# A change to a kernel

A Trainium2 kernel in raw Bass. Each change is traced through the code before it is run; then its result is given, and at the end why.

## The kernel

This version passes the check below. Parts that the changes do not touch are left out, as marked.

~~~python
from contextlib import ExitStack
import numpy as np
import concourse.bass as bass
from concourse import mybir
def gnn_layer(nc, x, src, dst, edge_attr, wm000, wm011, wm101, wm110, lm0, lm1,
              wu000, wu011, wu101, wu110, lu0, lu1, out):
    f32, i32 = mybir.dt.float32, mybir.dt.int32
    ALU, ACT, AX = mybir.AluOpType, mybir.ActivationFunctionType, mybir.AxisListType
    N, D = x.shape
    E = src.shape[0]
    M0, M1 = lm0.shape[0], lm1.shape[0]
    V = 3 * M1
    P = 128
    NB = 25
    B = N // NB
    assert B * NB == N and B <= P and M0 + V == D
    EC = -(-E // P)
    TAIL = E - (P - 1) * EC
    assert 0 < TAIL <= EC
    SC = 17
    NSC = EC // SC
    assert NSC * SC == EC
    REC = 6
    GT = 4
    GE = GT * P
    NG = (E - NB) // GE + NB
    NSLOT = 4
    NT = NG * GT
    DUMP = P * NT
    NPAD = P * EC - E
    GH, GD, GR, GV = 0, D, 2 * D, 2 * D + 3 * M0
    GW = GV + M1
    HALF = GW // 2
    NCH = -(-GW // P)
    GREST = GW - (NCH - 1) * P
    MAGIC = 12582912.0
    FAN_M = M0 + M1
# ... lines 38 to 40 left out
    C0 = M0 * M0 // P
    C1 = M1 * M1 // P
    NC = C0 + C1
    TQ = 4
    NQ = NC // TQ
    VP = 16
    h_dram = nc.dram_tensor("h_dram", (N, D), f32, kind="Internal").ap()
    rec_dram = nc.dram_tensor("rec_dram", (P * NT + NPAD, REC), f32, kind="Internal").ap()
    ctx = ExitStack()
    with ctx:
        def sb(name, shape, dt=f32):
            return ctx.enter_context(nc.sbuf_tensor(name, shape, dt))
        def sem(name):
            return ctx.enter_context(nc.semaphore(name))
        h_sb = sb("h_sb", [B, NB, D])
        hx_sb = sb("hx_sb", [B, NB, D])
        G = sb("G", [P, NB, 2, HALF])
        ident = sb("ident", [P, P])
        Wm = sb("Wm", [P, NCH, D])
        W0 = sb("W0", [P, NC, M0])
        W011 = sb("W011", [M0, M1, M1])
        W101 = sb("W101", [M0, M1, M1])
        L0 = sb("L0", [M0, M0])
        L1 = sb("L1", [V, V])
# ... lines 65 to 71 left out
        HB = (NB + 1) // 2
        ZB = -(-NT * REC // GW)
        early = ExitStack()
        def eb(name, shape, dt=f32):
            return early.enter_context(nc.sbuf_tensor(name, shape, dt))
# ... lines 77 to 90 left out
        stage = eb("stage", [P, 2, SC, REC])
        stage_row = eb("stage_row", [P, 2, SC], i32)
        mv = eb("mv", [B, 4, NB])
        big = early.enter_context(nc.sbuf_tensor("one_hot_blocks", [P, NB + 1, EC], f32))
        scan = early.enter_context(nc.sbuf_tensor("running_places", [P, HB, EC], f32))
        cps = early.enter_context(nc.psum_tensor("count_prefix", [P, 2, NB + 1], f32))
        with early, nc.Block() as block:
            @block.sync
            def _(sp):
                sp.wait_ge(s["edge_memset"], 3)
                for tile, dram in ((src_i, src), (dst_i, dst)):
                    sp.dma_start(tile[0:P - 1, :], dram[0:(P - 1) * EC].rearrange("(p t) -> p t", t=EC)
                                 ).then_inc(s["edges_loaded"], 16)
                    sp.dma_start(tile[P - 1:P, 0:TAIL], dram[(P - 1) * EC:E].rearrange("(p t) -> p t", p=1)
                                 ).then_inc(s["edges_loaded"], 16)
                sp.dma_start(ea[0:P - 1, :, :], edge_attr[0:(P - 1) * EC, :].rearrange("(p t) c -> p t c", t=EC)
                             ).then_inc(s["attrs_loaded"], 16)
                sp.dma_start(ea[P - 1:P, 0:TAIL, :], edge_attr[(P - 1) * EC:E, :].rearrange("(p t) c -> p t c", p=1)
                             ).then_inc(s["attrs_loaded"], 16)
                sp.dma_start(hx_sb[:, :, :], x.rearrange("(b p) f -> p b f", p=B)).then_inc(s["nodes_loaded"], 16)
                sp.wait_ge(s["consts_made"], 1)
                sp.dma_start(rec_dram[0:P * NT, :].rearrange("(p t) c -> p (t c)", p=P),
                             G[:, 0:ZB, :, :].rearrange("p b i f -> p (b i f)")[:, 0:NT * REC]
                             ).then_inc(s["zero_sent"], 16)
                sp.wait_ge(s["weights_zeroed"], 2)
                wl = s["weights_loaded"]
                def rows(r0, n, c0, w):
                    done = 0
                    while done < n:
                        c, p = divmod(r0 + done, P)
                        m = min(n - done, P - p)
                        sp.dma_start(Wm[p:p + m, c, c0:c0 + w.shape[1]], w[done:done + m, :]).then_inc(wl, 16)
                        done += m
                        loads.append(1)
                pass
                rows(GH, M0, 0, lm0)
                rows(GD, M0, 0, wm000[:, 0, :])
                rows(GV, M1, 0, wm110[:, 0, :])
                for k in range(3):
                    rows(GH + M0 + k * M1, M1, M0 + k * M1, lm1)
                    rows(GD + M0 + k * M1, M1, M0 + k * M1, wm101[:, 0, :])
                    rows(GR + k * M0, M0, M0 + k * M1, wm011[:, 0, :])
                    sp.dma_start(L1[k * M1:(k + 1) * M1, k * M1:(k + 1) * M1], lu1).then_inc(wl, 16)
                sp.dma_start(L0[:, :], lu0).then_inc(wl, 16)
                sp.dma_start(W0[:, 0:C0, :], wu000.rearrange("u v w -> (u v) w").rearrange("(c p) w -> p c w", p=P)
                             ).then_inc(wl, 16)
                sp.dma_start(W0[:, C0:NC, :], wu110.rearrange("u v w -> (u v) w").rearrange("(c p) w -> p c w", p=P)
                             ).then_inc(wl, 16)
                sp.dma_start(W011[:, :, :], wu011).then_inc(wl, 16)
                sp.dma_start(W101[:, :, :], wu101.rearrange("u v w -> v u w")).then_inc(wl, 16)
                n_weights.append(len(loads) + 3 + 5)
                sp.wait_ge(s["h_ready"], 2)
                sp.dma_start(h_dram.rearrange("(b p) f -> p b f", p=B), h_sb[:, :, :]).then_inc(s["h_stored"], 16)
                sp.wait_ge(s["h_stored"], 16)
            @block.gpsimd
            def _(pool):
                pool.memset(src_i[96:P, TAIL:EC], N).then_inc(s["edge_memset"], 1)
                pool.memset(dst_i[96:P, TAIL:EC], 0).then_inc(s["edge_memset"], 1)
                pool.memset(ea[96:P, TAIL:EC, :], 0.0).then_inc(s["edge_memset"], 1)
                pool.wait_ge(s["edge_memset"], 3)
                pool.memset(G[:, 0:ZB, :, :], 0.0).then_inc(s["consts_made"], 1)
                pool.memset(ones[:, :], 1.0).then_inc(s["consts_made"], 1)
                pool.memset(lower[:, :], 0.0).then_inc(s["consts_made"], 1)
                pool.memset(ident[:, :], 0.0).then_inc(s["consts_made"], 1)
                pool.wait_ge(s["consts_made"], 4)
                pool.affine_select(out=lower[:, :], in_=lower[:, :], compare_op=ALU.is_ge, fill=1.0,
                                   base=0, pattern=[[-1, P]], channel_multiplier=1).then_inc(s["consts_made"], 1)
                pool.affine_select(out=ident[:, :], in_=ident[:, :], compare_op=ALU.not_equal, fill=1.0,
                                   base=0, pattern=[[-1, P]], channel_multiplier=1).then_inc(s["consts_made"], 1)
                pool.iota(gidx[:, :], pattern=[[1, NG]], base=0, channel_multiplier=0,
                          allow_small_or_imprecise_dtypes=True).then_inc(s["consts_made"], 1)
                pool.wait_ge(s["consts_made"], 7)
                pool.memset(Wm[:, :, :], 0.0).then_inc(s["weights_zeroed"], 1)
                pool.memset(L1[:, :], 0.0).then_inc(s["weights_zeroed"], 1)
                pool.memset(G[:, ZB:NB, :, :], 0.0).then_inc(s["G_zeroed"], 1)
                pool.wait_ge(s["zero_sent"], 16)
                def step(t, slot):
                    pool.wait_ge(s[f"staged{slot}"], 4 * (t // 2 + 1))
                    for j in range(SC):
                        pool.indirect_dma_start(rec_dram, bass.IndirectOffsetOnAxis(ap=stage_row[:, slot, j:j + 1], axis=0),
                                                stage[:, slot, j, :], None).then_inc(s[f"scattered{slot}"], 16)
                with pool.Fori(0, NSC // 2) as i:
                    for slot in range(2):
                        pool.wait_ge(s[f"staged{slot}"], 4 * i + 4)
                        pool.sem_inc(s["scatters_begun"], 1)
                        for j in range(SC):
                            pool.indirect_dma_start(
                                rec_dram, bass.IndirectOffsetOnAxis(ap=stage_row[:, slot, j:j + 1], axis=0),
                                stage[:, slot, j, :], None).then_inc(s[f"scattered{slot}"], 16)
                for t in range(NSC // 2 * 2, NSC):
                    step(t, t % 2)
                pool.wait_ge(s["scattered0"], 16 * SC * ((NSC + 1) // 2))
                pool.wait_ge(s["scattered1"], 16 * SC * (NSC // 2))
            @block.tensor
            def _(pe):
                pe.wait_ge(s["consts_made"], 7)
                pe.wait_ge(s["counts_ready"], 1)
                pe.matmul(cps[:, 0, :], lower[:, :], cnt[:, :], start=True, stop=True)
                pe.matmul(cps[:, 1, :], ones[:, :], cnt[:, :], start=True, stop=True).then_inc(s["prefix_ready"], 1)
# ... lines 190 to 194 left out
                def step(c0, slot, value):
                    act.wait_ge(s[f"scattered{slot}"], value) if value is not None else None
                    cols = bass.ds(c0, SC)
                    act.activation(stage_row[:, slot, :], row_f[:, cols], ACT.Copy).then_inc(s[f"staged{slot}"], 1)
                    act.activation(stage[:, slot, :, 0], local[:, cols], ACT.Copy).then_inc(s[f"staged{slot}"], 1)
                    act.activation(stage[:, slot, :, 1].bitcast(i32), dst_i[:, cols], ACT.Copy
                                   ).then_inc(s[f"staged{slot}"], 1)
                    act.activation(stage[:, slot, :, 2:6], ea[:, cols, :], ACT.Copy).then_inc(s[f"staged{slot}"], 1)
# ... lines 203 to 208 left out
                def scaled(ap, c):
                    act.activation(ap, ap, ACT.Copy, scale=float(c)).then_inc(ws, 1)
# ... lines 211 to 315 left out
        rec = sums.enter_context(nc.sbuf_tensor("rec", [P, NSLOT, GT, REC], f32))
        Z = sums.enter_context(nc.sbuf_tensor("Z", [P, NSLOT, GT, GW], f32))
        O = sums.enter_context(nc.sbuf_tensor("O", [P, NSLOT, GT, B], f32))
        rv = sums.enter_context(nc.sbuf_tensor("rv", [P, 2, GT, 3, M1], f32))
        rs = sums.enter_context(nc.sbuf_tensor("rs", [P, 2, GT, M1], f32))
        nodes = sums.enter_context(nc.sbuf_tensor("node_numbers", [P, B], f32))
        gp = sums.enter_context(nc.psum_tensor("G_part", [P, 2, 2, 512], f32))
# ... lines 323 to 327 left out
        LOOPS, LEFT = divmod(NG, NSLOT)
        rec_rows = rec_dram[0:P * NT, :].rearrange("(p t) c -> p t c", p=P)
        def groups(eng, body):
            with eng.Fori(0, LOOPS) as i:
                for slot in range(NSLOT):
# ... lines 333 to 335 left out
        with sums, nc.Block() as block:
            @block.sync
            def _(sp):
                def load(g, turn, slot):
                    sp.wait_ge(q["G_part_ready"], g + 1)
                    sp.dma_start(rec[:, slot, :, :], rec_rows[:, bass.ds(g * GT, GT), :]).then_inc(rec_in[slot], 16)
                groups(sp, load)
            @block.gpsimd
            def _(pool):
                pool.iota(nodes[:, :], pattern=[[1, B]], base=1, channel_multiplier=0,
                          allow_small_or_imprecise_dtypes=True).then_inc(q["numbers_made"], 1)
                def gather(g, turn, slot):
                    pool.wait_ge(q["G_part_ready"], g + 1)
                    pool.wait_ge(rec_in[slot], turn * 16 + 16)
                    pool.sem_inc(q["gathers_begun"], 1)
                    for j in range(GT):
                        pool.indirect_dma_start(
                            Z[:, slot, j, 0:D], None, h_dram,
                            bass.IndirectOffsetOnAxis(ap=rec[:, slot, j, 1:2].bitcast(i32), axis=0)
                        ).then_inc(gathered[slot], 16)
                groups(pool, gather)
            @block.scalar
            def _(act):
                def dist(g, turn, slot):
                    act.wait_ge(gathered[slot], turn * (16 * GT) + 16 * GT)
                    for j in range(GT):
                        act.activation(Z[:, slot, j, GD:GD + D], Z[:, slot, j, GH:GH + D], ACT.Copy,
                                       scale=rec[:, slot, j, 5:6]).then_inc(q["dist_products"], 1)
                groups(act, dist)
            @block.tensor
            def _(pe):
                pe.sem_inc(q["G_part_ready"], NSLOT)
                def product(g, turn, slot):
                    pe.wait_ge(q["products"], 3 * g + 3)
                    pe.wait_ge(q["dist_products"], GT * g + GT)
                    pe.wait_ge(q["G_added"], g + 1)
                    for j in range(GT):
                        for i in range(2):
                            last = pe.matmul(gp[0:B, slot % 2, i, 0:HALF], O[:, slot, j, :],
                                             Z[:, slot, j, i * HALF:(i + 1) * HALF], start=j == 0, stop=j == GT - 1)
                    last.then_inc(q["G_part_ready"], 1)
                groups(pe, product)
            @block.vector
            def _(dve):
                dve.sem_inc(q["G_added"], 2)
                dve.wait_ge(q["numbers_made"], 1)
                def add(g, slot, at):
                    dve.wait_ge(q["G_part_ready"], g + 1 + NSLOT)
                    dve.wait_ge(q["G_added"], g + 2)
                    dve.tensor_tensor(G[0:B, bass.ds(at, 1), :, :], G[0:B, bass.ds(at, 1), :, :],
                                      gp[0:B, slot % 2:slot % 2 + 1, :, 0:HALF], ALU.add).then_inc(q["G_added"], 1)
                def products(g, turn, slot):
                    c = rec[:, slot, :, :]
                    zs = Z[:, slot, :, :]
                    h = slot % 2
                    dve.wait_ge(rec_in[slot], turn * 16 + 16)
                    dve.wait_ge(q["G_part_ready"], g + 1)
                    dve.tensor_tensor(O[:, slot, :, :], nodes[:, None, :].broadcast_to([P, GT, B]),
                                      c[:, :, 0:1].broadcast_to([P, GT, B]), ALU.is_equal).then_inc(q["products"], 1)
                    dve.wait_ge(gathered[slot], turn * (16 * GT) + 16 * GT)
                    dve.tensor_tensor(rv[:, h, :, :, :], zs[:, :, M0:D].rearrange("p j (k u) -> p j k u", k=3),
                                      c[:, :, 2:5].unsqueeze(3).broadcast_to([P, GT, 3, M1]), ALU.mult
# ... lines 398 to 424 left out
        def ub(name, shape):
            return up.enter_context(nc.sbuf_tensor(name, shape, f32))
        Gs = ub("Gs", [B, 2, GW])
        hs = ub("hs", [B, 2, D])
        GT_ = ub("GT", [P, 2, NCH, B])
        h0T = ub("h0T", [M0, 2, B])
        h1T = ub("h1T", [V, 2, B])
        a_sb = ub("agg", [B, 2, D])
        a0T = ub("a0T", [M0, 2, B])
        C = ub("C", [B, 2, 3, 2 * M1])
        pairs = ub("pairs", [B, 2, NC * P])
        q3 = ub("q3", [B, 3, M1 * M1])
        PT = ub("PT", [P, 2, TQ, B])
        prod = ub("prod", [B, 3, 2 * M1, M1])
        vsum = ub("vsum", [B, 2, 3, M1])
        o1 = ub("o1", [B, 2, V])
        res = ub("res", [B, 2, D])
        psA = up.enter_context(nc.psum_tensor("psA", [P, 512], f32))
        psO = up.enter_context(nc.psum_tensor("psO", [P, 512], f32))
        psT = up.enter_context(nc.psum_tensor("psT", [P, 4, 512], f32))
        psP = up.enter_context(nc.psum_tensor("psP", [P, 2, 512], f32))
        u = {n: sem(n) for n in (
            "block_staged", "staged_free", "trA", "evacA", "C_ready", "T_ready", "T_free",
            "pairs_v", "pairs_p", "p_step", "chunks_tr", "chunks_out", "pt_free", "O_ready", "O_free",
            "prod_done", "vsum_done", "o1_done", "res_done", "store_free", "a_transposes_begun")}
        stored = [sem("stored0"), sem("stored1")]
        def blocks(eng, body):
            with eng.Fori(0, NB // 2) as i:
                for slot in range(2):
                    body(i * 2 + slot, i, slot)
            for b in range(NB // 2 * 2, NB):
                body(b, NB // 2, b % 2)
        out_v = out.rearrange("(b p) f -> p b f", p=B)
        with up, nc.Block() as block:
            @block.scalar
            def _(act):
                act.sem_inc(u["evacA"], 1)
                act.sem_inc(u["chunks_out"], 2)
                def step(b, turn, slot):
                    act.wait_ge(u["staged_free"], b + 1)
                    act.activation(Gs[:, slot, :], G[0:B, bass.ds(b, 1), :, :].rearrange("p b i f -> p (b i f)"),
                                   ACT.Copy).then_inc(u["block_staged"], 1)
                    act.activation(hs[:, slot, :], h_sb[:, bass.ds(b, 1), :].rearrange("p b f -> p (b f)"),
                                   ACT.Copy).then_inc(u["block_staged"], 1)
                    act.wait_ge(u["trA"], 4 * b + 1)
                    act.activation(GT_[:, slot, 0:4, :], psA[:, 0:4 * B].rearrange("p (c n) -> p c n", c=4), ACT.Copy
                                   ).then_inc(u["evacA"], 1)
                    act.wait_ge(u["trA"], 4 * b + 2)
                    act.activation(GT_[0:GREST, slot, 4, :], psA[0:GREST, 0:B], ACT.Copy).then_inc(u["evacA"], 1)
                    act.activation(h0T[:, slot, :], psA[0:M0, B:2 * B], ACT.Copy).then_inc(u["evacA"], 1)
                    act.activation(h1T[:, slot, :], psA[0:V, 2 * B:3 * B], ACT.Copy).then_inc(u["evacA"], 1)
                    act.wait_ge(u["trA"], 4 * b + 3)
                    act.activation(a_sb[:, slot, :], psA[0:B, 0:D], ACT.Copy).then_inc(u["evacA"], 1)
                    act.activation(C[:, slot, :, 0:M1], psA[0:B, M0:D].rearrange("p (k u) -> p k u", k=3), ACT.Copy
                                   ).then_inc(u["evacA"], 1)
                    act.activation(C[:, slot, :, M1:2 * M1], hs[:, slot, M0:D].rearrange("p (k u) -> p k u", k=3),
                                   ACT.Copy).then_inc(u["evacA"], 1)
                    act.wait_ge(u["trA"], 4 * b + 4)
                    act.activation(a0T[:, slot, :], psA[0:M0, 0:B], ACT.Copy).then_inc(u["evacA"], 1)
                    for c in range(NQ):
                        act.wait_ge(u["chunks_tr"], b * NQ + c + 1)
                        act.wait_ge(u["pt_free"], b * NQ + c + 1)
                        act.activation(PT[:, c % 2, :, :], psP[:, c % 2, 0:TQ * B].rearrange("p (c n) -> p c n", c=TQ),
                                       ACT.Copy).then_inc(u["chunks_out"], 1)
                blocks(act, step)
            NEV = 8
            @block.tensor
            def _(pe):
                pe.sem_inc(u["staged_free"], 2)
                pe.sem_inc(u["pt_free"], 2)
                def step(b, turn, slot):
                    idn = ident[0:B, 0:B]
                    pe.wait_ge(u["block_staged"], 2 * b + 2)
                    pe.wait_ge(u["evacA"], NEV * b + 1)
                    for c in range(4):
                        last = pe.transpose(psA[:, c * B:(c + 1) * B], Gs[:, slot, c * P:(c + 1) * P], idn)
                    last.then_inc(u["trA"], 1)
                    pe.wait_ge(u["evacA"], NEV * b + 2)
                    pe.transpose(psA[0:GREST, 0:B], Gs[:, slot, 4 * P:GW], idn)
                    pe.transpose(psA[0:M0, B:2 * B], hs[:, slot, 0:M0], idn)
                    pe.transpose(psA[0:V, 2 * B:3 * B], hs[:, slot, M0:D], idn).then_inc(u["trA"], 1)
                    pe.wait_ge(u["evacA"], NEV * b + 5)
                    for c in range(NCH):
                        k = P if c < NCH - 1 else GREST
                        last = pe.matmul(psA[0:B, 0:D], GT_[0:k, slot, c, :], Wm[0:k, c, :],
                                         start=c == 0, stop=c == NCH - 1)
                    last.then_inc(u["trA"], 1)
                    pe.wait_ge(u["evacA"], NEV * b + 8)
                    pe.sem_inc(u["a_transposes_begun"], 1)
                    pe.transpose(psA[0:M0, 0:B], a_sb[:, slot, 0:M0], idn).then_inc(u["trA"], 1)
                    pe.wait_ge(u["T_free"], b + 1)
                    for i in range(2):
                        pe.matmul(psT[0:B, i, :], h0T[:, slot, :], W011[:, i * 16:(i + 1) * 16, :].rearrange("p v w -> p (v w)"),
                                  start=True, stop=True)
                    pe.wait_ge(u["evacA"], NEV * b + 9)
                    for i in range(2):
                        last = pe.matmul(psT[0:B, 2 + i, :], a0T[:, slot, :],
                                         W101[:, i * 16:(i + 1) * 16, :].rearrange("p v w -> p (v w)"), start=True, stop=True)
                    last.then_inc(u["T_ready"], 1)
                    pe.wait_ge(u["O_free"], b + 1)
                    pe.matmul(psO[0:B, M0:D], h1T[:, slot, :], L1[:, :], start=True, stop=True)
                    pe.matmul(psO[0:B, 0:M0], h0T[:, slot, :], L0[:, :], start=True, stop=False)
                    for c in range(NQ + 1):
                        if c < NQ:
                            if c == 0:
                                pe.wait_ge(u["pairs_v"], b + 1)
                                pe.wait_ge(u["pairs_p"], 2 * b + 3)
                            pe.wait_ge(u["chunks_out"], b * NQ + c + 1)
# ... lines 533 to 536 left out
                            last.then_inc(u["chunks_tr"], 1)
                        if c > 0:
                            e = c - 1
                            pe.wait_ge(u["chunks_out"], b * NQ + e + 3)
                            for m in range(TQ):
                                ch = e * TQ + m
                                last = pe.matmul(psO[0:B, 0:M0], PT[:, e % 2, m, :], W0[:, ch, :],
                                                 start=False, stop=ch == NC - 1)
                            last.then_inc(u["pt_free"], 1)
                    pe.wait_ge(u["pt_free"], b * NQ + NQ + 2)
                    pe.sem_inc(u["O_ready"], 1)
                    pe.sem_inc(u["staged_free"], 1)
                blocks(pe, step)
            @block.gpsimd
            def _(pool):
                pool.sem_inc(u["pairs_p"], 1)
                def step(b, turn, slot):
                    pool.wait_ge(u["evacA"], NEV * b + 8)
                    pool.wait_ge(u["staged_free"], b + 1)
                    a, h = a_sb[:, slot, :], hs[:, slot, :]
                    pool.wait_ge(u["pairs_p"], 2 * b + 1)
                    for k in range(3):
                        lo = M0 + k * M1
                        pool.tensor_tensor(q3[:, k, :].rearrange("p (u v) -> p u v", v=M1),
                                           h[:, lo:lo + M1].unsqueeze(2).broadcast_to([B, M1, M1]),
                                           a[:, None, lo:lo + M1].broadcast_to([B, M1, M1]), ALU.mult
                                           ).then_inc(u["p_step"], 1)
                    dst = pairs[:, slot, C0 * P:NC * P]
                    pool.wait_ge(u["p_step"], 4 * b + 3)
                    pool.tensor_tensor(q3[:, 0, :], q3[:, 0, :], q3[:, 1, :], ALU.add
                                       ).then_inc(u["p_step"], 1)
                    pool.wait_ge(u["p_step"], 4 * b + 4)
                    pool.tensor_tensor(dst, q3[:, 0, :], q3[:, 2, :], ALU.add).then_inc(u["pairs_p"], 1)
                    pool.tensor_tensor(pairs[:, slot, (M0 - VP) * M0:M0 * M0].rearrange("p (u v) -> p u v", v=M0),
                                       h[:, M0 - VP:M0].unsqueeze(2).broadcast_to([B, VP, M0]),
                                       a[:, None, 0:M0].broadcast_to([B, VP, M0]), ALU.mult
                                       ).then_inc(u["pairs_p"], 1)
                blocks(pool, step)
            @block.vector
            def _(dve):
                dve.sem_inc(u["T_free"], 1)
                dve.sem_inc(u["O_free"], 1)
                def finish(b, slot):
                    at = bass.ds(b, 1)
                    dve.wait_ge(u["O_ready"], b + 1)
                    o = res[:, slot, :]
                    dve.tensor_tensor(o1[:, slot, :], psO[0:B, M0:D], vsum[:, slot, :, :].rearrange("p k w -> p (k w)"),
                                      ALU.add).then_inc(u["o1_done"], 1)
                    dve.tensor_tensor(o[:, None, 0:M0], psO[0:B, None, 0:M0], hx_sb[:, at, 0:M0], ALU.add
                                      ).then_inc(u["res_done"], 1)
                    dve.wait_ge(u["o1_done"], b + 1)
                    dve.tensor_tensor(o[:, None, M0:D].rearrange("p b (u k) -> p b u k", k=3),
                                      o1[:, slot, None, :].rearrange("p b (k u) -> p b u k", k=3),
                                      hx_sb[:, at, M0:D].rearrange("p b (u k) -> p b u k", k=3), ALU.add
                                      ).then_inc(u["res_done"], 1)
                    dve.wait_ge(u["res_done"], 2 * b + 2)
                    dve.sem_inc(u["O_free"], 1)
                def step(b, turn, slot):
                    dve.wait_ge(u["evacA"], NEV * b + 8)
                    dve.wait_ge(u["staged_free"], b + 1)
                    a, h = a_sb[:, slot, :], hs[:, slot, :]
                    dve.tensor_tensor(pairs[:, slot, 0:(M0 - VP) * M0].rearrange("p (u v) -> p u v", v=M0),
                                      h[:, 0:M0 - VP].unsqueeze(2).broadcast_to([B, M0 - VP, M0]),
                                      a[:, None, 0:M0].broadcast_to([B, M0 - VP, M0]), ALU.mult
                                      ).then_inc(u["pairs_v"], 1)
                    dve.wait_ge(u["T_ready"], b + 1)
                    for k in range(3):
                        last = dve.tensor_tensor(
                            prod[:, k, :, :], psT[0:B, :, :].rearrange("p i (c w) -> p (i c) w", w=M1),
                            C[:, slot, k, :].unsqueeze(2).broadcast_to([B, 2 * M1, M1]), ALU.mult)
                        last.then_inc(u["prod_done"], 1)
                    dve.wait_ge(u["prod_done"], 3 * b + 3)
                    dve.sem_inc(u["T_free"], 1)
                    dve.tensor_reduce(vsum[:, slot, :, :], prod[:, :, :, :].rearrange("p k c w -> p k w c"), AX.X, ALU.add
                                      ).then_inc(u["vsum_done"], 1)
                    dve.wait_ge(u["vsum_done"], b + 1)
                    dve.wait_ge(u["store_free"], b + 1)
                    finish(b, slot)
                blocks(dve, step)
            @block.sync
            def _(sp):
                def store(b, turn, slot):
                    sp.wait_ge(u["res_done"], 2 * b + 2)
                    sp.dma_start(out_v[:, bass.ds(b, 1), :], res[:, slot, None, :]).then_inc(stored[slot], 16)
                    sp.wait_ge(stored[slot], turn * 16 + 16)
                    sp.sem_inc(u["store_free"], 1)
                sp.sem_inc(u["store_free"], 2)
                blocks(sp, store)
                sp.wait_ge(stored[0], 16 * ((NB + 1) // 2))
                sp.wait_ge(stored[1], 16 * (NB // 2))
_INS = ["x", "src", "dst", "edge_attr_4"] + ["L0_gnn_" + n for n in (
    "wm000", "wm011", "wm101", "wm110", "lm0", "lm1", "wu000", "wu011", "wu101", "wu110", "lu0", "lu1")]
def kernel(**inputs):
# ... lines 630 to 633 left out
    for name in _INS:
        a = np.ascontiguousarray(inputs[name])
        arrays[f"in_{name}"] = a
        args.append(nc.dram_tensor(f"in_{name}", a.shape, mybir.dt.from_np(a.dtype), kind="ExternalInput").ap())
    shape = arrays["in_x"].shape
    args.append(nc.dram_tensor("out", shape, mybir.dt.float32, kind="ExternalOutput").ap())
# ... lines 640 to 643 left out
~~~

## The check

Each version is built for the chip and then run in the instruction-level simulator with its race detector on. The run must end, and the outputs must be finite and agree with the reference within bounds. A version can fail by a data race, a semaphore race, a deadlock, NaN or inf, wrong values, a read of memory that it has not written, or a refusal by the build. The simulator fills memory that was never written with NaN and refuses most reads of bytes that still belong to an earlier tile.

## Change 1, to the kernel above

~~~diff
--- before.py
+++ after.py
@@ -44,6 +44,7 @@
     TQ = 4
     NQ = NC // TQ
     VP = 16
+    VA = 15
     h_dram = nc.dram_tensor("h_dram", (N, D), f32, kind="Internal").ap()
     rec_dram = nc.dram_tensor("rec_dram", (P * NT + NPAD, REC), f32, kind="Internal").ap()
     ctx = ExitStack()
@@ -438,190 +439,251 @@
         prod = ub("prod", [B, 3, 2 * M1, M1])
         vsum = ub("vsum", [B, 2, 3, M1])
         o1 = ub("o1", [B, 2, V])
+        sums_sb = ub("sums_sb", [B, 2, D])
         res = ub("res", [B, 2, D])
         psA = up.enter_context(nc.psum_tensor("psA", [P, 512], f32))
         psO = up.enter_context(nc.psum_tensor("psO", [P, 512], f32))
         psT = up.enter_context(nc.psum_tensor("psT", [P, 4, 512], f32))
         psP = up.enter_context(nc.psum_tensor("psP", [P, 2, 512], f32))
         u = {n: sem(n) for n in (
-            "block_staged", "staged_free", "trA", "evacA", "C_ready", "T_ready", "T_free",
-            "pairs_v", "pairs_p", "p_step", "chunks_tr", "chunks_out", "pt_free", "O_ready", "O_free",
-            "prod_done", "vsum_done", "o1_done", "res_done", "store_free", "a_transposes_begun")}
+            "block_staged", "preparing", "prepared", "T_ready", "products_made", "vsum_ready",
+            "pairs_by_vector", "pairs_by_pool", "pairs_by_scalar", "pool_step",
+            "chunks_transposed", "chunks_copied", "chunks_summed", "o1_ready", "res_ready", "res_stored",
+            "a0_transposes_begun", "sums_copied")}
+        NPREP = 8
+        out_v = out.rearrange("(b p) f -> p b f", p=B)
+        PREP_AT = (0, 1, 2, 4)
+        T_AT = 6
         stored = [sem("stored0"), sem("stored1")]
-        def blocks(eng, body):
-            with eng.Fori(0, NB // 2) as i:
+        def pipelined(eng, step):
+            loops = (NB - 2) // 2
+            with eng.Fori(0, loops) as i:
                 for slot in range(2):
-                    body(i * 2 + slot, i, slot)
-            for b in range(NB // 2 * 2, NB):
-                body(b, NB // 2, b % 2)
-        out_v = out.rearrange("(b p) f -> p b f", p=B)
+                    step(i * 2 + slot, slot, i * 2 + slot + 1)
+            for b in range(2 * loops, NB):
+                step(b, b % 2, b + 1 if b + 1 < NB else None)
+        def pairs_free(b):
+            return 1 if isinstance(b, int) and b == 0 else b * NQ - NQ + 2
         with up, nc.Block() as block:
             @block.scalar
             def _(act):
-                act.sem_inc(u["evacA"], 1)
-                act.sem_inc(u["chunks_out"], 2)
-                def step(b, turn, slot):
-                    act.wait_ge(u["staged_free"], b + 1)
+                act.sem_inc(u["chunks_copied"], 2)
+                act.sem_inc(u["prepared"], 1)
+                act.sem_inc(u["sums_copied"], 1)
+                def stage(b, slot):
                     act.activation(Gs[:, slot, :], G[0:B, bass.ds(b, 1), :, :].rearrange("p b i f -> p (b i f)"),
                                    ACT.Copy).then_inc(u["block_staged"], 1)
                     act.activation(hs[:, slot, :], h_sb[:, bass.ds(b, 1), :].rearrange("p b f -> p (b f)"),
                                    ACT.Copy).then_inc(u["block_staged"], 1)
-                    act.wait_ge(u["trA"], 4 * b + 1)
-                    act.activation(GT_[:, slot, 0:4, :], psA[:, 0:4 * B].rearrange("p (c n) -> p c n", c=4), ACT.Copy
-                                   ).then_inc(u["evacA"], 1)
-                    act.wait_ge(u["trA"], 4 * b + 2)
-                    act.activation(GT_[0:GREST, slot, 4, :], psA[0:GREST, 0:B], ACT.Copy).then_inc(u["evacA"], 1)
-                    act.activation(h0T[:, slot, :], psA[0:M0, B:2 * B], ACT.Copy).then_inc(u["evacA"], 1)
-                    act.activation(h1T[:, slot, :], psA[0:V, 2 * B:3 * B], ACT.Copy).then_inc(u["evacA"], 1)
-                    act.wait_ge(u["trA"], 4 * b + 3)
-                    act.activation(a_sb[:, slot, :], psA[0:B, 0:D], ACT.Copy).then_inc(u["evacA"], 1)
-                    act.activation(C[:, slot, :, 0:M1], psA[0:B, M0:D].rearrange("p (k u) -> p k u", k=3), ACT.Copy
-                                   ).then_inc(u["evacA"], 1)
-                    act.activation(C[:, slot, :, M1:2 * M1], hs[:, slot, M0:D].rearrange("p (k u) -> p k u", k=3),
-                                   ACT.Copy).then_inc(u["evacA"], 1)
-                    act.wait_ge(u["trA"], 4 * b + 4)
-                    act.activation(a0T[:, slot, :], psA[0:M0, 0:B], ACT.Copy).then_inc(u["evacA"], 1)
+                def prepare(b, slot, part):
+                    act.wait_ge(u["preparing"], 4 * b + 1 + part)
+                    def copy(dst, of):
+                        act.activation(dst, of, ACT.Copy).then_inc(u["prepared"], 1)
+                    if part == 0:
+                        copy(GT_[:, slot, 0:4, :], psA[:, 0:4 * B].rearrange("p (c n) -> p c n", c=4))
+                    elif part == 1:
+                        copy(GT_[0:GREST, slot, 4, :], psA[0:GREST, 0:B])
+                        copy(h0T[:, slot, :], psA[0:M0, B:2 * B])
+                        copy(h1T[:, slot, :], psA[0:V, 2 * B:3 * B])
+                    elif part == 2:
+                        copy(a_sb[:, slot, :], psA[0:B, 0:D])
+                        copy(C[:, slot, :, 0:M1], psA[0:B, M0:D].rearrange("p (k u) -> p k u", k=3))
+                        copy(C[:, slot, :, M1:2 * M1], hs[:, slot, M0:D].rearrange("p (k u) -> p k u", k=3))
+                    else:
+                        copy(a0T[:, slot, :], psA[0:M0, 0:B])
+                def pair(b, slot, r):
+                    row = M0 - VP - VA + r
+                    act.activation(pairs[:, slot, row * M0:(row + 1) * M0], a_sb[:, slot, 0:M0], ACT.Copy,
+                                   scale=hs[:, slot, row:row + 1]).then_inc(u["pairs_by_scalar"], 1)
+                def all_pairs(b, slot, rows):
+                    act.wait_ge(u["prepared"], NPREP * b + 8)
+                    for r in rows:
+                        pair(b, slot, r)
+                def step(b, slot, nxt):
                     for c in range(NQ):
-                        act.wait_ge(u["chunks_tr"], b * NQ + c + 1)
-                        act.wait_ge(u["pt_free"], b * NQ + c + 1)
+                        act.wait_ge(u["chunks_transposed"], b * NQ + c + 1)
+                        act.wait_ge(u["chunks_summed"], b * NQ + c + 1)
                         act.activation(PT[:, c % 2, :, :], psP[:, c % 2, 0:TQ * B].rearrange("p (c n) -> p c n", c=TQ),
-                                       ACT.Copy).then_inc(u["chunks_out"], 1)
-                blocks(act, step)
-            NEV = 8
+                                       ACT.Copy).then_inc(u["chunks_copied"], 1)
+                        if nxt is not None:
+                            if c in PREP_AT:
+                                prepare(nxt, 1 - slot, PREP_AT.index(c))
+                            if c >= NQ - VA // 3:
+                                r = 3 * (c - NQ + VA // 3)
+                                all_pairs(nxt, 1 - slot, range(r, r + 3))
+                    act.wait_ge(u["chunks_summed"], b * NQ + NQ + 2)
+                    act.activation(sums_sb[:, slot, :], psO[0:B, 0:D], ACT.Copy).then_inc(u["sums_copied"], 1)
+                    if not isinstance(b, int) or b + 2 < NB:
+                        stage(b + 2, slot)
+                stage(0, 0)
+                for part in range(4):
+                    prepare(0, 0, part)
+                all_pairs(0, 0, range(VA))
+                stage(1, 1)
+                pipelined(act, step)
             @block.tensor
             def _(pe):
-                pe.sem_inc(u["staged_free"], 2)
-                pe.sem_inc(u["pt_free"], 2)
-                def step(b, turn, slot):
-                    idn = ident[0:B, 0:B]
-                    pe.wait_ge(u["block_staged"], 2 * b + 2)
-                    pe.wait_ge(u["evacA"], NEV * b + 1)
-                    for c in range(4):
-                        last = pe.transpose(psA[:, c * B:(c + 1) * B], Gs[:, slot, c * P:(c + 1) * P], idn)
-                    last.then_inc(u["trA"], 1)
-                    pe.wait_ge(u["evacA"], NEV * b + 2)
-                    pe.transpose(psA[0:GREST, 0:B], Gs[:, slot, 4 * P:GW], idn)
-                    pe.transpose(psA[0:M0, B:2 * B], hs[:, slot, 0:M0], idn)
-                    pe.transpose(psA[0:V, 2 * B:3 * B], hs[:, slot, M0:D], idn).then_inc(u["trA"], 1)
-                    pe.wait_ge(u["evacA"], NEV * b + 5)
-                    for c in range(NCH):
-                        k = P if c < NCH - 1 else GREST
-                        last = pe.matmul(psA[0:B, 0:D], GT_[0:k, slot, c, :], Wm[0:k, c, :],
-                                         start=c == 0, stop=c == NCH - 1)
-                    last.then_inc(u["trA"], 1)
-                    pe.wait_ge(u["evacA"], NEV * b + 8)
-                    pe.sem_inc(u["a_transposes_begun"], 1)
-                    pe.transpose(psA[0:M0, 0:B], a_sb[:, slot, 0:M0], idn).then_inc(u["trA"], 1)
-                    pe.wait_ge(u["T_free"], b + 1)
+                pe.sem_inc(u["chunks_summed"], 2)
+                idn = ident[0:B, 0:B]
+                def prepare(b, slot, part):
+                    if part == 0:
+                        pe.wait_ge(u["block_staged"], 2 * b + 2)
+                        pe.wait_ge(u["prepared"], NPREP * b + 1)
+                        for c in range(4):
+                            last = pe.transpose(psA[:, c * B:(c + 1) * B], Gs[:, slot, c * P:(c + 1) * P], idn)
+                    elif part == 1:
+                        pe.wait_ge(u["prepared"], NPREP * b + 2)
+                        pe.transpose(psA[0:GREST, 0:B], Gs[:, slot, 4 * P:GW], idn)
+                        pe.transpose(psA[0:M0, B:2 * B], hs[:, slot, 0:M0], idn)
+                        last = pe.transpose(psA[0:V, 2 * B:3 * B], hs[:, slot, M0:D], idn)
+                    elif part == 2:
+                        pe.wait_ge(u["prepared"], NPREP * b + 5)
+                        for c in range(NCH):
+                            k = P if c < NCH - 1 else GREST
+                            last = pe.matmul(psA[0:B, 0:D], GT_[0:k, slot, c, :], Wm[0:k, c, :],
+                                             start=c == 0, stop=c == NCH - 1)
+                    else:
+                        pe.wait_ge(u["prepared"], NPREP * b + 8)
+                        pe.sem_inc(u["a0_transposes_begun"], 1)
+                        last = pe.transpose(psA[0:M0, 0:B], a_sb[:, slot, 0:M0], idn)
+                    last.then_inc(u["preparing"], 1)
+                def first_products(b, slot):
+                    pe.wait_ge(u["products_made"], 3 * b + 1)
+                    pe.wait_ge(u["prepared"], NPREP * b + 9)
                     for i in range(2):
-                        pe.matmul(psT[0:B, i, :], h0T[:, slot, :], W011[:, i * 16:(i + 1) * 16, :].rearrange("p v w -> p (v w)"),
-                                  start=True, stop=True)
-                    pe.wait_ge(u["evacA"], NEV * b + 9)
+                        pe.matmul(psT[0:B, i, :], h0T[:, slot, :],
+                                  W011[:, i * 16:(i + 1) * 16, :].rearrange("p v w -> p (v w)"), start=True, stop=True)
                     for i in range(2):
                         last = pe.matmul(psT[0:B, 2 + i, :], a0T[:, slot, :],
-                                         W101[:, i * 16:(i + 1) * 16, :].rearrange("p v w -> p (v w)"), start=True, stop=True)
+                                         W101[:, i * 16:(i + 1) * 16, :].rearrange("p u w -> p (u w)"),
+                                         start=True, stop=True)
                     last.then_inc(u["T_ready"], 1)
-                    pe.wait_ge(u["O_free"], b + 1)
+                def linear(b, slot):
+                    pe.wait_ge(u["sums_copied"], b + 1)
                     pe.matmul(psO[0:B, M0:D], h1T[:, slot, :], L1[:, :], start=True, stop=True)
                     pe.matmul(psO[0:B, 0:M0], h0T[:, slot, :], L0[:, :], start=True, stop=False)
+                def step(b, slot, nxt):
+                    pe.wait_ge(u["pairs_by_vector"], b + 1)
+                    pe.wait_ge(u["pairs_by_scalar"], VA * b + VA)
+                    pe.wait_ge(u["pairs_by_pool"], 2 * b + 3)
                     for c in range(NQ + 1):
                         if c < NQ:
-                            if c == 0:
-                                pe.wait_ge(u["pairs_v"], b + 1)
-                                pe.wait_ge(u["pairs_p"], 2 * b + 3)
-                            pe.wait_ge(u["chunks_out"], b * NQ + c + 1)
+                            pe.wait_ge(u["chunks_copied"], b * NQ + c + 1)
                             for m in range(TQ):
                                 ch = c * TQ + m
                                 last = pe.transpose(psP[:, c % 2, m * B:(m + 1) * B],
                                                     pairs[:, slot, ch * P:(ch + 1) * P], idn)
-                            last.then_inc(u["chunks_tr"], 1)
+                            last.then_inc(u["chunks_transposed"], 1)
+                        if nxt is not None and c in PREP_AT:
+                            prepare(nxt, 1 - slot, PREP_AT.index(c))
+                        if nxt is not None and c == T_AT:
+                            first_products(nxt, 1 - slot)
+                        if c == 1:
+                            linear(b, slot)
                         if c > 0:
-                            e = c - 1
-                            pe.wait_ge(u["chunks_out"], b * NQ + e + 3)
+                            pe.wait_ge(u["chunks_copied"], b * NQ + c + 2)
                             for m in range(TQ):
-                                ch = e * TQ + m
-                                last = pe.matmul(psO[0:B, 0:M0], PT[:, e % 2, m, :], W0[:, ch, :],
+                                ch = (c - 1) * TQ + m
+                                last = pe.matmul(psO[0:B, 0:M0], PT[:, (c - 1) % 2, m, :], W0[:, ch, :],
                                                  start=False, stop=ch == NC - 1)
-                            last.then_inc(u["pt_free"], 1)
-                    pe.wait_ge(u["pt_free"], b * NQ + NQ + 2)
-                    pe.sem_inc(u["O_ready"], 1)
-                    pe.sem_inc(u["staged_free"], 1)
-                blocks(pe, step)
+                            last.then_inc(u["chunks_summed"], 1)
+                for part in range(4):
+                    prepare(0, 0, part)
+                first_products(0, 0)
+                pipelined(pe, step)
             @block.gpsimd
             def _(pool):
-                pool.sem_inc(u["pairs_p"], 1)
-                def step(b, turn, slot):
-                    pool.wait_ge(u["evacA"], NEV * b + 8)
-                    pool.wait_ge(u["staged_free"], b + 1)
+                pool.sem_inc(u["pairs_by_pool"], 1)
+                def make_pairs(b, slot):
+                    pool.wait_ge(u["prepared"], NPREP * b + 8)
+                    pool.wait_ge(u["chunks_summed"], pairs_free(b))
+                    pool.wait_ge(u["pairs_by_pool"], 2 * b + 1)
                     a, h = a_sb[:, slot, :], hs[:, slot, :]
-                    pool.wait_ge(u["pairs_p"], 2 * b + 1)
                     for k in range(3):
                         lo = M0 + k * M1
                         pool.tensor_tensor(q3[:, k, :].rearrange("p (u v) -> p u v", v=M1),
                                            h[:, lo:lo + M1].unsqueeze(2).broadcast_to([B, M1, M1]),
                                            a[:, None, lo:lo + M1].broadcast_to([B, M1, M1]), ALU.mult
-                                           ).then_inc(u["p_step"], 1)
-                    dst = pairs[:, slot, C0 * P:NC * P]
-                    pool.wait_ge(u["p_step"], 4 * b + 3)
-                    pool.tensor_tensor(q3[:, 0, :], q3[:, 0, :], q3[:, 1, :], ALU.add
-                                       ).then_inc(u["p_step"], 1)
-                    pool.wait_ge(u["p_step"], 4 * b + 4)
-                    pool.tensor_tensor(dst, q3[:, 0, :], q3[:, 2, :], ALU.add).then_inc(u["pairs_p"], 1)
+                                           ).then_inc(u["pool_step"], 1)
+                    pool.wait_ge(u["pool_step"], 4 * b + 3)
+                    pool.tensor_tensor(q3[:, 0, :], q3[:, 0, :], q3[:, 1, :], ALU.add).then_inc(u["pool_step"], 1)
+                    pool.wait_ge(u["pool_step"], 4 * b + 4)
+                    pool.tensor_tensor(pairs[:, slot, C0 * P:NC * P], q3[:, 0, :], q3[:, 2, :], ALU.add
+                                       ).then_inc(u["pairs_by_pool"], 1)
                     pool.tensor_tensor(pairs[:, slot, (M0 - VP) * M0:M0 * M0].rearrange("p (u v) -> p u v", v=M0),
                                        h[:, M0 - VP:M0].unsqueeze(2).broadcast_to([B, VP, M0]),
                                        a[:, None, 0:M0].broadcast_to([B, VP, M0]), ALU.mult
-                                       ).then_inc(u["pairs_p"], 1)
-                blocks(pool, step)
+                                       ).then_inc(u["pairs_by_pool"], 1)
+                def step(b, slot, nxt):
+                    if nxt is not None:
+                        make_pairs(nxt, 1 - slot)
+                make_pairs(0, 0)
+                pipelined(pool, step)
             @block.vector
             def _(dve):
-                dve.sem_inc(u["T_free"], 1)
-                dve.sem_inc(u["O_free"], 1)
+                dve.sem_inc(u["products_made"], 1)
+                dve.sem_inc(u["res_ready"], 3)
+                dve.sem_inc(u["vsum_ready"], 1)
+                def make_pairs(b, slot):
+                    dve.wait_ge(u["prepared"], NPREP * b + 8)
+                    dve.wait_ge(u["chunks_summed"], pairs_free(b))
+                    rows = M0 - VP - VA
+                    dve.tensor_tensor(pairs[:, slot, 0:rows * M0].rearrange("p (u v) -> p u v", v=M0),
+                                      hs[:, slot, 0:rows].unsqueeze(2).broadcast_to([B, rows, M0]),
+                                      a_sb[:, slot, None, 0:M0].broadcast_to([B, rows, M0]), ALU.mult
+                                      ).then_inc(u["pairs_by_vector"], 1)
+                def second_products(b, slot):
+                    dve.wait_ge(u["T_ready"], b + 1)
+                    dve.wait_ge(u["vsum_ready"], b + 1)
+                    for k in range(3):
+                        dve.tensor_tensor(
+                            prod[:, k, :, :], psT[0:B, :, :].rearrange("p i (c w) -> p (i c) w", w=M1),
+                            C[:, slot, k, :].unsqueeze(2).broadcast_to([B, 2 * M1, M1]), ALU.mult
+                        ).then_inc(u["products_made"], 1)
+                def vector_sums(b, slot):
+                    dve.wait_ge(u["products_made"], 3 * b + 4)
+                    dve.tensor_reduce(vsum[:, slot, :, :], prod[:, :, :, :].rearrange("p k c w -> p k w c"), AX.X, ALU.add
+                                      ).then_inc(u["vsum_ready"], 1)
                 def finish(b, slot):
                     at = bass.ds(b, 1)
-                    dve.wait_ge(u["O_ready"], b + 1)
-                    o = res[:, slot, :]
-                    dve.tensor_tensor(o1[:, slot, :], psO[0:B, M0:D], vsum[:, slot, :, :].rearrange("p k w -> p (k w)"),
-                                      ALU.add).then_inc(u["o1_done"], 1)
-                    dve.tensor_tensor(o[:, None, 0:M0], psO[0:B, None, 0:M0], hx_sb[:, at, 0:M0], ALU.add
-                                      ).then_inc(u["res_done"], 1)
-                    dve.wait_ge(u["o1_done"], b + 1)
+                    o, ps = res[:, slot, :], sums_sb[:, slot, :]
+                    dve.wait_ge(u["sums_copied"], b + 2)
+                    dve.wait_ge(u["res_stored"], b + 1)
+                    dve.wait_ge(u["vsum_ready"], b + 2)
+                    dve.tensor_tensor(o1[:, slot, :], ps[:, M0:D], vsum[:, slot, :, :].rearrange("p k w -> p (k w)"),
+                                      ALU.add).then_inc(u["o1_ready"], 1)
+                    dve.tensor_tensor(o[:, None, 0:M0], ps[:, None, 0:M0], hx_sb[:, at, 0:M0], ALU.add
+                                      ).then_inc(u["res_ready"], 1)
+                    dve.wait_ge(u["o1_ready"], b + 1)
                     dve.tensor_tensor(o[:, None, M0:D].rearrange("p b (u k) -> p b u k", k=3),
                                       o1[:, slot, None, :].rearrange("p b (k u) -> p b u k", k=3),
                                       hx_sb[:, at, M0:D].rearrange("p b (u k) -> p b u k", k=3), ALU.add
-                                      ).then_inc(u["res_done"], 1)
-                    dve.wait_ge(u["res_done"], 2 * b + 2)
-                    dve.sem_inc(u["O_free"], 1)
-                def step(b, turn, slot):
-                    dve.wait_ge(u["evacA"], NEV * b + 8)
-                    dve.wait_ge(u["staged_free"], b + 1)
-                    a, h = a_sb[:, slot, :], hs[:, slot, :]
-                    dve.tensor_tensor(pairs[:, slot, 0:(M0 - VP) * M0].rearrange("p (u v) -> p u v", v=M0),
-                                      h[:, 0:M0 - VP].unsqueeze(2).broadcast_to([B, M0 - VP, M0]),
-                                      a[:, None, 0:M0].broadcast_to([B, M0 - VP, M0]), ALU.mult
-                                      ).then_inc(u["pairs_v"], 1)
-                    dve.wait_ge(u["T_ready"], b + 1)
-                    for k in range(3):
-                        last = dve.tensor_tensor(
-                            prod[:, k, :, :], psT[0:B, :, :].rearrange("p i (c w) -> p (i c) w", w=M1),
-                            C[:, slot, k, :].unsqueeze(2).broadcast_to([B, 2 * M1, M1]), ALU.mult)
-                        last.then_inc(u["prod_done"], 1)
-                    dve.wait_ge(u["prod_done"], 3 * b + 3)
-                    dve.sem_inc(u["T_free"], 1)
-                    dve.tensor_reduce(vsum[:, slot, :, :], prod[:, :, :, :].rearrange("p k c w -> p k w c"), AX.X, ALU.add
-                                      ).then_inc(u["vsum_done"], 1)
-                    dve.wait_ge(u["vsum_done"], b + 1)
-                    dve.wait_ge(u["store_free"], b + 1)
-                    finish(b, slot)
-                blocks(dve, step)
+                                      ).then_inc(u["res_ready"], 1)
+                def step(b, slot):
+                    second_products(b, slot)
+                    if not isinstance(b, int) or b > 0:
+                        finish(b - 1, 1 - slot)
+                    vector_sums(b, slot)
+                    if not isinstance(b, int) or b + 1 < NB:
+                        make_pairs(b + 1, 1 - slot)
+                make_pairs(0, 0)
+                step(0, 0)
+                loops = (NB - 2) // 2
+                with dve.Fori(0, loops) as i:
+                    for n in range(2):
+                        step(i * 2 + n + 1, 1 - n)
+                for b in range(2 * loops + 1, NB):
+                    step(b, b % 2)
+                finish(NB - 1, (NB - 1) % 2)
             @block.sync
             def _(sp):
-                def store(b, turn, slot):
-                    sp.wait_ge(u["res_done"], 2 * b + 2)
+                sp.sem_inc(u["res_stored"], 2)
+                def store(b, slot, nxt):
+                    sp.wait_ge(u["res_ready"], 2 * b + 5)
                     sp.dma_start(out_v[:, bass.ds(b, 1), :], res[:, slot, None, :]).then_inc(stored[slot], 16)
-                    sp.wait_ge(stored[slot], turn * 16 + 16)
-                    sp.sem_inc(u["store_free"], 1)
-                sp.sem_inc(u["store_free"], 2)
-                blocks(sp, store)
+                    sp.wait_ge(stored[slot], (b - slot) * 8 + 16)
+                    sp.sem_inc(u["res_stored"], 1)
+                pipelined(sp, store)
                 sp.wait_ge(stored[0], 16 * ((NB + 1) // 2))
                 sp.wait_ge(stored[1], 16 * (NB // 2))
 _INS = ["x", "src", "dst", "edge_attr_4"] + ["L0_gnn_" + n for n in (
~~~

### Trace

1. Hunks.
- Hunk 1 adds `VA = 15`.
- Hunk 2 adds SBUF `sums_sb [B, 2, D]`, renames the semaphores, and replaces `blocks` by `pipelined` and `pairs_free`.
- ScalarE prepares block b+1 inside block b's chunk loop, writes VA rows of `pairs`, copies `psO` to `sums_sb`, and stages block b+2.
- TensorE is split into `prepare`, `first_products` and `linear`.
- GpSimd builds pairs one block ahead.
- VectorE reads `sums_sb` instead of `psO` and finishes one block late.
- The SP waits are renumbered.
- Among the removed waits: `staged_free`, `O_free`, `O_ready`, `T_free`.

2. Shapes. The W011 slices of 16 rows fill 512 columns over two halves, so M1 = 32 and V = 96. M0 is not printed. GW = 2D + 3·M0 + 32 needs NCH = 5. With M0 = 64: D = 160, GW = 544, GREST = 32, C0 = 32, C1 = 8, NQ = 10. NQ = 10 is assumed below. Then `c >= NQ - VA // 3` covers c = 5..9 and rows 0..14, and the row split is 33 + 15 + 16 = 64. The scalar `pair` uses an SBUF fp32 pointer scale, and the `psO` copy is a ScalarE read of PSUM. Both are legal operands. `sums_sb` adds 1280 bytes per partition.

3. Counts. `prepared` starts at 1 and gains 8 per block, so the waits 8b+1, +2, +5, +8 and +9 match the old `evacA` values. `chunks_summed` starts at 2 and reaches bNQ+NQ+2 after block b, which is the wait before the `sums_sb` copy. `pipelined` runs 11 loops over b = 0..21, then b = 22, 23, 24, with `nxt` None at 24. `stage(b + 2, slot)` runs up to b = 22 and stages block 24. VectorE runs step 0, steps 1..22 in the loop with slot `1 - n`, then 23, 24 and `finish(24)`. SP at b = 3 waits for `stored1` ≥ (3−1)·8+16 = 32, the second store of that slot. `res_ready` is 3+2(b+1) = 2b+5 after `finish(b)`. The counts agree.

4. Deadlock? TensorE in step b at c=0 calls prepare(b+1, 0), which needs `block_staged` ≥ 2b+4. The prologue `stage(1, 1)` or the end of ScalarE step b−1 supplies it. That ScalarE step needs only block b−1's sums, which TensorE has already issued. `first_products(b+1)` at c=6 needs `products_made` ≥ 3b+4, from `second_products(b)`, which needs `T_ready` from step b−1. The head of step b needs `pairs_by_vector` ≥ b+1, from VectorE step b−1. That step passes `finish(b-2)`, needing `sums_copied` ≥ b, given at the end of ScalarE step b−2. No cycle forms.

5. `psO`. `linear(b)` waits for `sums_copied` ≥ b+1, which is the copy of block b−1. It is issued at c=1 before the first accumulating matmul. The `L1` matmul comes first, then `L0` with `start=True`, so the group's bits are set last. The copy reads after the last sum. Both directions are closed.

6. `sums_sb`. Copy b overwrites the slot that `finish(b-2)` read. `finish(b-2)` runs in VectorE step b−1, before `make_pairs(b)`. TensorE step b waits for `pairs_by_vector` ≥ b+1, and the copy waits for the sums of step b. The order rests on a later instruction of the same engine, and the Trainium skill, "PSUM — Partial Sum Buffer", calls the VectorE queue strict FIFO. The reads of `ps` also carry increments: `o1_ready` is waited on by VectorE itself. The `res_ready` increment of the second op is not waited on by VectorE, so that read is covered only by in-order retirement. This is a residual risk.

7. `stage(b+2, slot)` overwrites `hs[:, slot]` and `Gs[:, slot]` after `chunks_summed` ≥ bNQ+NQ+2. Readers of block b, beside ScalarE's own copy of `hs` into `C` in part 2, which `prepared` ≥ 8b+8 covers:
- TensorE transposes were evacuated earlier under `preparing`.
- VectorE `make_pairs(b)` is covered through `pairs_by_vector`.
- ScalarE pairs are covered through `pairs_by_scalar` ≥ 15b+15.
- GpSimd is covered through `pairs_by_pool` ≥ 2b+3 and its own `pool_step` waits.
All four lie behind the head of TensorE step b.

8. `a_sb`, `h0T`, `h1T`, `a0T`, `GT_` for block b+1 are written in ScalarE step b, into the slot of block b−1. The TensorE readers `linear(b-1)`, `first_products(b-1)` and parts 2 and 3 of `prepare` for block b−1 precede the sums of block b−1, which ScalarE waited for at the end of step b−1. The same Trainium skill page states that matmuls complete in program order. The pair readers of `a_sb` are covered as in step 7.

9. `pairs`. VectorE and GpSimd write block b after `pairs_free(b)` = (b−1)NQ+2, meaning block b−2 is fully summed and so transposed. For b = 1 this is 2. ScalarE's rows for b+1 follow its own wait for the sums of b−1. `all_pairs` waits for `prepared` before reading `a_sb`. Its reads of `hs` follow `block_staged` through TensorE.

10. `C`. ScalarE writes `C[:, 1-slot]` for block b+1 in step b at c=2 (part 2). The previous reader is `second_products(b-1)`. Is that read ordered before the write? The write waits for `preparing` ≥ 4(b+1)+3, issued in TensorE step b. That step's head waits for `pairs_by_vector` ≥ b+1, from `make_pairs(b)`. In VectorE step b−1 that call follows `vector_sums(b-1)`, whose wait `products_made` ≥ 3(b−1)+4 covers all three products. For b = 1 the chain is `step(0, 0)`, then `make_pairs(1)`. The chain holds.

11. `psT`, `prod`, `vsum`, `o1`, `res`.
- `first_products(b)` waits for 3b+1, the end of the reads of block b−1.
- `second_products(b)` waits for `vsum_ready` ≥ b+1, the reduce of b−1 that read `prod`.
- `finish(b)` waits for `vsum_ready` ≥ b+2, its own reduce.
- `vector_sums(b)` overwrites the `vsum` slot read by `finish(b-2)`, behind the `o1_ready` wait.
- `res` waits for `res_stored` ≥ b+1, the store of b−2. That store followed `res_ready`, which also covers the earlier read of the `o1` slot.

12. Semaphore race? `prepared`, `chunks_*` and `products_made` each have one incrementing engine. Each `stored[slot]` has one DMA in flight, since SP waits before the next store. The new initial `sem_inc` calls come before any engine increment on the same semaphore. The waits on `products_made` ≥ 1, `sums_copied` ≥ 1 and `vsum_ready` ≥ 1 need that initial increment, and later increments depend on those waits. `pairs_free(0)` = 1 is met by one increment of 2. One point remains to check: ScalarE increments both `pairs_by_scalar` and `prepared`. The waits name values reached in one fixed sequence, so one increment meets each.

13. `psA`, `psP`. Each `psA` part waits for the previous evacuation, and part 0 of b+1 waits for 8(b+1)+1, the `a0T` copy of b. The `psP` and `PT` waits equal the old ones with e = c−1. The banks of `psA`, `psO`, `psT` and `psP` are distinct tensors, and `psO` is now read by ScalarE alone.

14. Weighing. No certain fault was found. The riskiest new access is the ScalarE write of `sums_sb[:, slot]` over the read in `finish(b-2)`, closed by `pe.wait_ge(u["pairs_by_vector"], b + 1)` together with VectorE's queue order. The next riskiest is the `C` overwrite, closed by the same line. A data race reported there is the possible failure, and the value of M0 is assumed. The forecast is a pass.

Verdict before the run: it passes the check (chance of passing: 66 in 100).

### Result

The version passed the check.

## Why change 1 passed

A near version failed with a data race:

~~~text
PsumBankConflict: PSUM bank conflict (core 0): DVE READ(psO) and the earlier PE WRITE(psO) both use PSUM bank 1, partitions 0-31, and nothing orders them: the earlier instruction is PE instruction #1095 and engine DVE is only synchronized with PE instructions through #1094.
Prior Instruction I-1799 :  PE Matmult wait:S[res_ready]>=R[PE_tmp_1796] out=[dt.float32@psO_set+224:[[512, 125], [1, 96]]] in=[dt.float32@L1_set:[[96, 96], [1, 96]], dt.float32@h1T_set+125:[[250, 96], [1, 125]]] start_tensor_calc=True stop_tensor_calc=True tile_size=(128, 128) tile_position=(0, 0) 
[cut]
~~~

From that version to this one (the hunks that bear on the fault; 2 others are left out):

~~~diff
--- before.py
+++ after.py
@@ -469,4 +470,5 @@
                 act.sem_inc(u["chunks_copied"], 2)
                 act.sem_inc(u["prepared"], 1)
+                act.sem_inc(u["sums_copied"], 1)
                 def stage(b, slot):
                     act.activation(Gs[:, slot, :], G[0:B, bass.ds(b, 1), :, :].rearrange("p b i f -> p (b i f)"),
@@ -510,4 +512,6 @@
                                 r = 3 * (c - NQ + VA // 3)
                                 all_pairs(nxt, 1 - slot, range(r, r + 3))
+                    act.wait_ge(u["chunks_summed"], b * NQ + NQ + 2)
+                    act.activation(sums_sb[:, slot, :], psO[0:B, 0:D], ACT.Copy).then_inc(u["sums_copied"], 1)
                     if not isinstance(b, int) or b + 2 < NB:
                         stage(b + 2, slot)
@@ -556,10 +560,8 @@
                     last.then_inc(u["T_ready"], 1)
                 def linear(b, slot):
-                    pe.wait_ge(u["res_ready"], 2 * b + 1)
-                    o = psO[0:B, slot * D:(slot + 1) * D]
-                    pe.matmul(o[:, M0:D], h1T[:, slot, :], L1[:, :], start=True, stop=True)
-                    pe.matmul(o[:, 0:M0], h0T[:, slot, :], L0[:, :], start=True, stop=False)
+                    pe.wait_ge(u["sums_copied"], b + 1)
+                    pe.matmul(psO[0:B, M0:D], h1T[:, slot, :], L1[:, :], start=True, stop=True)
+                    pe.matmul(psO[0:B, 0:M0], h0T[:, slot, :], L0[:, :], start=True, stop=False)
                 def step(b, slot, nxt):
-                    linear(b, slot)
                     pe.wait_ge(u["pairs_by_vector"], b + 1)
                     pe.wait_ge(u["pairs_by_scalar"], VA * b + VA)
@@ -577,9 +579,11 @@
                         if nxt is not None and c == T_AT:
                             first_products(nxt, 1 - slot)
+                        if c == 1:
+                            linear(b, slot)
                         if c > 0:
                             pe.wait_ge(u["chunks_copied"], b * NQ + c + 2)
                             for m in range(TQ):
                                 ch = (c - 1) * TQ + m
-                                last = pe.matmul(psO[0:B, slot * D:slot * D + M0], PT[:, (c - 1) % 2, m, :], W0[:, ch, :],
+                                last = pe.matmul(psO[0:B, 0:M0], PT[:, (c - 1) % 2, m, :], W0[:, ch, :],
                                                  start=False, stop=ch == NC - 1)
                             last.then_inc(u["chunks_summed"], 1)
@@ -643,6 +647,6 @@
                 def finish(b, slot):
                     at = bass.ds(b, 1)
-                    o, ps = res[:, slot, :], psO[0:B, slot * D:(slot + 1) * D]
-                    dve.wait_ge(u["chunks_summed"], NQ * b + NQ + 2)
+                    o, ps = res[:, slot, :], sums_sb[:, slot, :]
+                    dve.wait_ge(u["sums_copied"], b + 2)
                     dve.wait_ge(u["res_stored"], b + 1)
                     dve.wait_ge(u["vsum_ready"], b + 2)
~~~

The weak place is `psO`, a `[P, 512]` fp32 tensor that fills one bank. The Trainium skill, "PSUM — Partial Sum Buffer", states that two engines on one bank × quadrant collide even at different columns. The message applies the same rule (bank 1, partitions 0-31).

The near version split the bank as `psO[0:B, slot * D:(slot + 1) * D]`. Its `linear` waited for `res_ready` ≥ 2b+1, the value after `finish(b-2)`, which guards the same slot only. I-1799 writes 96 columns at `psO_set+224`, which is 160 + 64: the `L1` matmul of slot 1. The DVE read is likely `finish(b-1)` on slot 0. Its only wait on a TensorE semaphore was `chunks_summed`, which fits synchronisation through #1094 and not #1095.

Here ScalarE alone reads `psO`. It waits for `chunks_summed` ≥ `b * NQ + NQ + 2` and copies into `sums_sb`. The next write is held by `pe.wait_ge(u["sums_copied"], b + 1)`. With the initial increment of 1, that value marks the copy of block b−1. VectorE reads SBUF after `sums_copied` ≥ b+2.

The original kernel also read `psO` from VectorE. There `O_ready` and `O_free` kept reads and writes of the whole bank apart.

The trace in hindsight. The forecast was right. Step 5 decided it by closing both directions on `psO`. Step 14 ranked the `sums_sb` overwrite as riskiest, while the near run shows the bank of `psO` as the place that broke.

Step 4 is false in "needs only block b−1's sums". That ScalarE step also waits on `chunks_transposed`, `preparing` and `prepared`. These come from TensorE step b−1 or from ScalarE itself, so no cycle follows.

Step 2 guessed M0 = 64. The offset 224 with width 96 fits M0 = 64 and D = 160.

The doubts in steps 6 and 12 are settled for the simulator only. The VectorE ordering that step 6 relies on is not run on the chip.

To carry over. When a change pipelines blocks so that TensorE starts the next block while another engine still reads the last result, check that the wait before the first matmul covers every reader of that PSUM bank. Two column slots inside one bank do not double-buffer.
